# A change to a kernel

A Trainium2 kernel in raw Bass. Each change is traced through the code before it is run; then its result is given, and at the end why.

## The inputs

The reference program's inputs, by name, type and shape:

~~~text
x: float32 [2, 512, 512]
ctx_1024: float32 [2, 1024, 256]
mask_BxS2_bf1: bool [2, 1024]
L0_attn_Wq: float32 [512, 2048]
L0_attn_Wk: float32 [512, 2048]
L0_attn_Wv: float32 [512, 2048]
L0_attn_Wo: float32 [2048, 512]
L0_xattn_Wq: float32 [512, 2048]
L0_xattn_Wk: float32 [256, 2048]
L0_xattn_Wv: float32 [256, 2048]
L0_xattn_Wo: float32 [2048, 512]
L0_xattn_gq: float32 [128]
L0_xattn_gk: float32 [128]
L0_ffn_gate_up_proj: float32 [4, 512, 1024]
L0_ffn_down_proj: float32 [4, 512, 512]
L1_attn_W_K: float32 [16, 128, 512]
L1_attn_W_Q: float32 [16, 128, 512]
L1_attn_W_V: float32 [16, 128, 512]
L1_attn_W_O: float32 [512, 2048]
L1_xattn_Wq: float32 [512, 2048]
L1_xattn_Wk: float32 [256, 1024]
L1_xattn_Wv: float32 [256, 1024]
L1_xattn_Wo: float32 [2048, 512]
L1_ffn_w_gate: float32 [1408, 512]
L1_ffn_w_up: float32 [1408, 512]
L1_ffn_w_down: float32 [512, 1408]
L1_ffn_up_reorder_index: int32 [512]
L1_ffn_down_reorder_index: int32 [1408]
~~~

## The kernel

This version passes the check below. Parts that the changes do not touch are left out, as marked.

~~~python
import numpy as np
import concourse.bass as bass
from concourse import mybir
from contextlib import ExitStack
F32, BF16, U8, I32 = mybir.dt.float32, mybir.dt.bfloat16, mybir.dt.uint8, mybir.dt.int32
ALU = mybir.AluOpType
ACT = mybir.ActivationFunctionType
AX = mybir.AxisListType
B, S, D, H, HD, SC, DC = 2, 512, 512, 16, 128, 1024, 256
P = 128
TOK = B * S
UNITS = B * H
QT = S // P
NT = TOK // P
XC, CC = D // P, DC // P
NEG = -1.0e30
EPS = 1e-5
ISQ = float(1.0 / np.sqrt(HD))
# ... lines 19 to 47 left out
    def before(self, n, qt=0, kinds=("K", "KN", "Q", "QN", "PV", "V")):
# ... lines 49 to 53 left out
FI = 1408
IT = FI // P
STAGES = ["self0", "cross0", "ffn0", "self1", "cross1", "ffn1"]
FP8_MAX = 448.0
BY_ACT = ("K", "Q", "PV", "V")
def build(nc, a, out):
    ctx = ExitStack()
    with ctx:
        def sb(name, shape, dt, where=ctx):
            return where.enter_context(nc.sbuf_tensor(name, shape, dt))
        sem = lambda name: ctx.enter_context(nc.semaphore(name))
        xf = sb("xf", [P, NT, D], F32)
        xT = [sb(f"xT_{s}", [P, XC, TOK], BF16) for s in ("hi", "lo")]
        cT = [sb(f"cT_{s}", [P, CC, B * SC], BF16) for s in ("hi", "lo")]
        oT = [sb(f"oT_{s}", [P, H, TOK], BF16) for s in ("hi", "lo")]
        raw_q = sb("raw_q", [P, 2, 512], F32)
        raw_kv = sb("raw_kv", [P, 2, 1024], F32)
        wq = [sb(f"wq_{s}", [P, 2, XC, HD], BF16) for s in ("hi", "lo")]
        wkv = [sb(f"wkv_{s}", [P, 2, 2 * XC * HD], BF16) for s in ("hi", "lo")]
        ident = sb("ident", [P, P], F32)
        causal_bias = sb("causal_bias", [P, 512], BF16)
        stat = sb("stat", [P, NT, 6], F32)
        mv = sb("mv", [P, NT, 2], F32)
# ... lines 77 to 82 stand in the diff
        ps = ctx.enter_context(nc.psum_tensor("ps", [P, 8, 512], F32))
        S_BANK, T_BANK, M_BANK = 0, 4, 6
        w_in = [sem("w_in0"), sem("w_in1")]
        x_in, const_in, const_ok = sem("x_in"), sem("const_in"), sem("const_ok")
        w_split = sem("w_split")
        pool_seq, dve_seq = sem("pool_seq"), sem("dve_seq")
        job_mm, job_hi, job_lo = sem("job_mm"), sem("job_hi"), sem("job_lo")
        sq_ok, k_log, k_norm, q_norm = sem("sq_ok"), sem("k_log"), sem("k_norm"), sem("q_norm")
        rope_sum, rope_hi, rope_lo = sem("rope_sum"), sem("rope_hi"), sem("rope_lo")
        s_mm, s_max, p_exp, r_inv, p_norm = sem("s_mm"), sem("s_max"), sem("p_exp"), sem("r_inv"), sem("p_norm")
        t_mm, t_hi, t_lo = sem("t_mm"), sem("t_hi"), sem("t_lo")
        y_mm, y_add, ln_var, ln_rstd, ln_x = sem("y_mm"), sem("y_add"), sem("ln_var"), sem("ln_rstd"), sem("ln_x")
        x_mm, x_hi, x_lo = sem("x_mm"), sem("x_hi"), sem("x_lo")
        out_ok = sem("out_ok")
        row_max = sem("row_max")
# ... lines 98 to 108 stand in the diff
        ledger, c = [], dict(job=0, hi=0, lo=CREDIT, sq=0, nrm=0, rope=0, s=0, x=0, split=0, win0=0, win1=0, ln=0, seq=0)
        for L in stages:
            if L is None:
                ledger.append(dict(c))
                c["ln"] += NT
# ... lines 114 to 119 left out
            c["lo"] += L.before(UNITS + 1)
            if L.rms:
                c["sq"] += L.before(UNITS + 1, kinds=("K", "Q"))
# ... lines 123 to 141 left out
        mem = []
        for li, L in enumerate(stages):
            s = ExitStack()
            m = {}
            hl = ("hi", "lo")
            if names[li] == "ffn0":
                m["raw_gu"] = sb("raw_gu", [P, XC, 2 * FFN_I], F32, s)
                m["raw_d"] = sb("raw_d", [P, FFN_I // P, D], F32, s)
                m["gu"] = [sb(f"gu_{k}", [P, 2, XC, 2 * FFN_I], BF16, s) for k in hl]
                m["d"] = [sb(f"d_{k}", [P, 2, FFN_I // P, D], BF16, s) for k in hl]
                m["sg"] = sb("sg", [P, 4, TOK // E], F32, s)
# ... lines 153 to 168 stand in the diff
                m["yt"] = sb("yt", [P, D], F32, s)
                flat0 = oT[0][:, :, :].rearrange("p h n -> p (h n)")
                flat1 = oT[1][:, :, :].rearrange("p h n -> p (h n)")
                m["wT"] = flat0[:, 0:2 * XC * FI].rearrange("p (c i) -> p c i", i=FI)
                m["wdT"] = flat1[:, 0:IT * D].rearrange("p (c i) -> p c i", i=D)
            if L is None:
                s.close()
                mem.append(m)
                continue
            m["q"] = [sb(f"q{li}_{k}", [P, 2, S], BF16, s) for k in hl]
            m["k"] = [sb(f"k{li}_{k}", [P, 2, L.kv], BF16, s) for k in hl]
            m["v"] = [sb(f"v{li}_{k}", [P, 2, L.kt, HD], BF16, s) for k in hl]
            m["p"] = sb(f"p{li}", [P, 2, L.kv], F32, s)
            m["pT"] = [sb(f"pT{li}_{k}", [P, 2, 8, S], BF16, s) for k in hl]
# ... lines 183 to 190 left out
                m["mx"] = sb("mx", [P, 2], F32, s)
# ... lines 192 to 197 left out
            mem.append(m)
        def tiles(name):
            if name == "ffn0":
                return [(4 * b + e, 4 + 2 * (e % 2) + b) for e in range(E) for b in range(B)]
            if name == "ffn1":
                return [(t, 7) for t in range(NT)]
            return [(t, t) for t in range(NT)]
        WJ = [("g", t) for t in range(IT)] + [("u", t) for t in range(IT)] + [("d", t) for t in range(D // P)]
        QJ = WJ + [("x", 0)]
        for t in range(NT):
# ... lines 208 to 218 stand in the diff
                    sp.wait_ge(job_mm, ledger[li]["job"])
                    for e in range(E):
                        if e:
                            sp.wait_ge(gu_lo, e)
                        sp.dma_start(m["raw_gu"][:, :, :], a["gu"][e]).then_inc(gu_in, 16)
                        if e:
                            sp.wait_ge(d_lo, e)
                        sp.dma_start(m["raw_d"][:, :, :], a["down"][e]).then_inc(d_in, 16)
# ... lines 227 to 237 stand in the diff
                c, base = ledger[li], ledger[li]["split"]
                if L.rope:
                    sp.dma_start(mem[li]["cos"][:, :], a["cos"]).then_inc(const_in, 16)
                    sp.dma_start(mem[li]["sin"][:, :], a["sin"]).then_inc(const_in, 16)
                if L.name == "cross0":
                    for k in range(4):
                        sp.wait_ge(w_split, base - 4 + k - 1)
                        sp.dma_start(raw_kv[:, k % 2, :], a["ctxT"][:, k, :]).then_inc(w_in[k % 2], 16)
                cols = 2 * L.chunks * HD
                def qkv(g, j, free):
                    if free is not None:
                        sp.wait_ge(w_split, free)
                    sp.dma_start(raw_q[:, j, :], a["wq" + L.name][bass.ds(2 * g + j, 1), :, :].rearrange("o p n -> p (o n)")).then_inc(w_in[j], 16)
                    if not L.gqa:
                        sp.dma_start(raw_kv[:, j, 0:cols], a["wkv" + L.name][bass.ds(2 * g + j, 1), :, :].rearrange("o p n -> p (o n)")).then_inc(w_in[j], 16)
                    elif j == 0:
                        sp.dma_start(raw_kv[:, j, 0:cols], a["wkv" + L.name][bass.ds(g, 1), :, :].rearrange("o p n -> p (o n)")).then_inc(w_in[j], 16)
                for j in range(2):
                    qkv(0, j, None if li == 0 else base + j - 1)
                if L.rms:
                    sp.wait_ge(ln_x, NT * li)
# ... lines 259 to 273 left out
        def _(pool):
            nseq = [0]
            def own(ins):
                nseq[0] += 1
                ins.then_inc(pool_seq, 1)
                pool.wait_ge(pool_seq, nseq[0])
# ... lines 280 to 288 left out
            def split_item(pairs, waits, item):
# ... lines 290 to 292 left out
                for dst, src in pairs:
                    last = nc.gpsimd.tensor_scalar(dst[0], src, 1.0, 1.0, ALU.mult, ALU.mult)
                last.then_inc(w_hi, 1)
                pool.wait_ge(w_hi, item)
                for dst, src in pairs:
                    last = nc.gpsimd.tensor_tensor(dst[1], src, dst[0], ALU.subtract)
                last.then_inc(w_split, 1)
            def qkv_splitter(li):
                L = stages[li]
                cols = 2 * L.chunks * HD
                def split_qkv(j, value, used, item):
                    pairs = [((wq[0][:, j, :, :].rearrange("p c d -> p (c d)"), wq[1][:, j, :, :].rearrange("p c d -> p (c d)")), raw_q[:, j, :])]
                    if not L.gqa or j == 0:
                        pairs.append(((wkv[0][:, j, 0:cols], wkv[1][:, j, 0:cols]), raw_kv[:, j, 0:cols]))
                    split_item(pairs, [(w_in[j], value)] + ([(job_mm, used)] if used is not None else []), item)
                return split_qkv
            def start_layer(li):
                L, c, m = stages[li], ledger[li], mem[li]
                if L.name == "cross0":
                    for k in range(4):
                        half, chunk = k // 2, k % 2
                        sl = slice(half * SC, (half + 1) * SC)
                        split_item([((cT[0][:, chunk, sl], cT[1][:, chunk, sl]), raw_kv[:, k % 2, :])],
                                   [(w_in[k % 2], c[f"win{k % 2}"] - 32 + 16 * (k // 2 + 1))], c["split"] - 4 + k + 1)
# ... lines 317 to 322 stand in the diff
                    t = tiles(names[li])[k][0]
                    pool.wait_ge(ln_var, c["ln"] + k + 1)
                    own(nc.gpsimd.tensor_scalar(rstd[:, t:t + 1], mv[:, t, 1:2], EPS, None, ALU.add))
                    nc.gpsimd.tensor_tensor(rstd[:, t:t + 1], rstd[:, t:t + 1], half_neg[:, 0:1], ALU.pow).then_inc(ln_rstd, 1)
                if L is not None and L.rms:
                    pool.wait_ge(const_in, 48)
                    nc.gpsimd.tensor_tensor(m["gg"][:, :], m["g"][:, 0:1], m["g"][:, 1:2], ALU.mult).then_inc(const_ok, 1)
                if L is not None and L.masked:
                    pool.wait_ge(const_in, 64)
                    nc.gpsimd.tensor_scalar(m["mb"][:, :, :], m["m8"][:, :, :], -NEG, NEG, ALU.mult, ALU.add).then_inc(const_ok, 1)
                if names[li] == "ffn0":
                    def gu_low(e):
                        pool.wait_ge(gu_hi, e + 1)
                        nc.gpsimd.tensor_tensor(m["gu"][1][:, e % 2, :, :], m["raw_gu"][:, :, :], m["gu"][0][:, e % 2, :, :], ALU.subtract).then_inc(gu_lo, 1)
                    gu_low(0)
                    gu_low(1)
                    for e in range(E + 1):
# ... lines 340 to 342 left out
                            inv_std(2 * e - 2)
                            inv_std(2 * e - 1)
                        if e + 2 < E:
# ... lines 346 to 375 stand in the diff
                    continue
                cols = 2 * L.chunks * HD
                pT = m["pT"]
# ... lines 379 to 381 left out
                def query_norms(n, it, qt, jobs):
                    for x, (kind, _) in enumerate(jobs):
                        if kind == "QN":
                            pool.wait_ge(job_lo, at(lambda n: c["lo"] + L.before(n, qt) + x + 1, n, it))
                            r = m["nq"][:, (n + 1) % 2, :]
                            nc.gpsimd.tensor_tensor(r, r, half_neg[:, 0:QT], ALU.pow).then_inc(q_norm, 1)
                def rope(n, it, qt, jobs):
                    for x, (kind, _) in enumerate(jobs):
# ... lines 390 to 393 left out
                        lo = lambda n: c["lo"] + L.before(n, qt) + x + 1
                        pool.wait_ge(job_hi, at(hi, n, it))
                        nc.gpsimd.tensor_tensor(m["swap"][:, r, :], m["swap"][:, r, :], m["sin"][:, :], ALU.mult).then_inc(rope_mul, 1)
# ... lines 397 to 399 left out
                def unit(n, it):
# ... lines 401 to 405 left out
                    for qt in range(QT):
# ... lines 407 to 410 left out
                        nc.gpsimd.tensor_scalar(m["p"][:, qt % 2, 0:w], m["p"][:, qt % 2, 0:w], ri[:, qt % 2:qt % 2 + 1], 1.0,
                                                ALU.mult, ALU.mult).then_inc(p_norm, 1)
# ... lines 413 to 416 left out
                for qt in range(QT):
                    if L.rope:
                        rope(-1, None, qt, L.jobs(-1, qt))
# ... lines 420 to 435 stand in the diff
            def x_part(n, t, bank):
                act.wait_ge(x_mm, n + 1)
                b, e = t // 4, t % 4
                nc.scalar.activation(xT[0][:, :, b * S + e:(b + 1) * S:4], ps[:, bank, :].rearrange("p (c n) -> p c n", c=XC), ACT.Copy).then_inc(x_hi, 1)
            nc.scalar.preload_act_table_set("natural_log_exp_and_others")
            for t in range(NT):
                x_part(t, t, t)
            for li, L in enumerate(stages):
                c, m = ledger[li], mem[li]
                if L is not None and li:
                    nc.scalar.preload_act_table_set("natural_log_exp_and_others")
                if names[li] == "ffn0":
                    def weights_hi(e):
                        if e >= 2:
                            act.wait_ge(y_mm, c["ln"] + 2 * (e - 1))
                        act.wait_ge(gu_in, 16 * (e + 1))
                        nc.scalar.activation(m["gu"][0][:, e % 2, :, :], m["raw_gu"][:, :, :], ACT.Copy).then_inc(gu_hi, 1)
                        act.wait_ge(d_in, 16 * (e + 1))
                        nc.scalar.activation(m["d"][0][:, e % 2, :, :], m["raw_d"][:, :, :], ACT.Copy).then_inc(d_hi, 1)
                    weights_hi(0)
                    weights_hi(1)
                    for e in range(E + 2):
                        if e < E:
                            for i in range(4):
# ... lines 460 to 462 left out
                                nc.scalar.activation(m["sg"][:, i, :], ps[:, i, 0:TOK // E], ACT.Silu).then_inc(silu_ok, 1)
                            act.wait_ge(prod_ok, 4 * (e + 1))
                            nc.scalar.activation(m["in"][0][:, e % 2, :, :], m["pr"][:, :, :], ACT.Copy).then_inc(inter_hi, 1)
                        if e >= 2:
                            for k in (2 * e - 4, 2 * e - 3):
                                x_part(NT + c["ln"] + k, *tiles("ffn0")[k])
                        if e + 2 < E:
                            weights_hi(e + 2)
                    continue
                if names[li] == "ffn1":
                    for k, (kind, t) in enumerate(QJ):
# ... lines 474 to 483 stand in the diff
                            nc.scalar.activation(m["wT"][:, o:o + XC, t * P:(t + 1) * P], lo[:, 0:XC, :], ACT.Copy).then_inc(q_T, 1)
                        elif kind == "x":
                            nc.scalar.activation(m["qxT"][:, t % 2, :, :], lo[:, 0:XC, :], ACT.Copy).then_inc(q_T, 1)
                        else:
                            dst = m["wdT"][:, :, t * P:(t + 1) * P] if kind == "d" else m["qtT"][:, t % 2, :, :]
                            nc.scalar.activation(dst[:, 0:8, :], lo[:, :, :], ACT.Copy)
                            nc.scalar.activation(dst[:, 8:IT, :], hi[:, 0:IT - 8, :], ACT.Copy).then_inc(q_T, 1)
# ... lines 491 to 497 stand in the diff
                    for x, (kind, half) in enumerate(jobs):
                        if kind not in BY_ACT:
                            continue
                        bank = ps[:, M_BANK + (L.before(n, qt) + x) % 2, :]
                        act.wait_ge(job_mm, at(lambda n: c["job"] + L.before(n, qt) + x + 1, n, it))
                        if kind == "PV":
                            h = at(L.head, n - 1, it)
                            pb = L.batch(n - 1)
                            o = oT[0][:, bass.ds(h, 1), pb * S:(pb + 1) * S]
                            src = bank.rearrange("p (o n) -> p o n", o=1)
                            if L.masked:
                                nc.scalar.activation(o, src, ACT.Copy, scale=m["any"][:, pb:pb + 1]).then_inc(job_hi, 1)
                            else:
                                nc.scalar.activation(o, src, ACT.Copy).then_inc(job_hi, 1)
                        elif kind == "V":
                            nc.scalar.activation(m["v"][0][:, L.kvslot(u), 4 * half:4 * half + 4, :], bank.rearrange("p (t d) -> p t d", d=HD), ACT.Copy).then_inc(job_hi, 1)
                        elif L.rope:
                            r = ("Q", "K").index(kind)
                            nc.scalar.activation(m["swap"][0:64, r, :], bank[64:128, :], ACT.Copy)
                            nc.scalar.activation(m["swap"][64:128, r, :], bank[0:64, :], ACT.Copy).then_inc(job_hi, 1)
# ... lines 518 to 542 left out
                def turned(n, it, qt):
                    for half in range(L.halves):
                        blocks = qt + 1 if L.causal else 4
                        idx = lambda n: c["x"] + (QT * n + qt) * L.halves + half
# ... lines 547 to 571 left out
                        rotated(-1, None, qt, L.jobs(-1, qt))
                    if L.rms:
                        key_norms(-1, None, qt, L.jobs(-1, qt))
                units(act, unit)
# ... lines 576 to 583 stand in the diff
            def own(ins):
                nseq[0] += 1
                ins.then_inc(dve_seq, 1)
                dve.wait_ge(dve_seq, nseq[0])
# ... lines 588 to 590 left out
            def x_part(n, t, bank):
                dve.wait_ge(x_hi, n + 1)
                b, e = t // 4, t % 4
                sl = slice(b * S + e, (b + 1) * S, 4)
# ... lines 595 to 600 stand in the diff
                    t, bank = tiles(names[li])[k]
# ... lines 602 to 608 stand in the diff
                        own(nc.vector.tensor_tensor(xf[:, t, :], m["yt"][:, :], xf[:, t, :], ALU.add))
                    else:
                        own(nc.vector.tensor_tensor(xf[:, t, :], ps[:, bank, :], xf[:, t, :], ALU.add))
                    own(nc.vector.bn_stats(stat[:, t, :], xf[:, t, :]))
                    nc.vector.bn_aggr(mv[:, t, :], stat[:, t, :]).then_inc(ln_var, 1)
                def normalise(k):
                    t = tiles(names[li])[k][0]
                    dve.wait_ge(ln_rstd, c["ln"] + k + 1)
                    dve.wait_ge(ln_var, c["ln"] + k + 1)
                    nc.vector.tensor_scalar(xf[:, t, :], xf[:, t, :], mv[:, t, 0:1], rstd[:, t:t + 1], ALU.subtract, ALU.mult).then_inc(ln_x, 1)
                if names[li] == "ffn0":
                    def down_low(e):
                        dve.wait_ge(d_hi, e + 1)
                        nc.vector.tensor_tensor(m["d"][1][:, e % 2, :, :], m["raw_d"][:, :, :], m["d"][0][:, e % 2, :, :], ALU.subtract).then_inc(d_lo, 1)
                    down_low(0)
                    down_low(1)
                    for e in range(E + 2):
                        if e < E:
                            for i in range(4):
# ... lines 628 to 631 left out
                                nc.vector.tensor_tensor(m["pr"][:, i, :], ps[:, i, TOK // E:2 * TOK // E], m["sg"][:, i, :], ALU.mult).then_inc(prod_ok, 1)
                            dve.wait_ge(inter_hi, e + 1)
                            nc.vector.tensor_tensor(m["in"][1][:, e % 2, :, :], m["pr"][:, :, :], m["in"][0][:, e % 2, :, :], ALU.subtract).then_inc(inter_lo, 1)
                        if e >= 2:
                            for k in (2 * e - 4, 2 * e - 3):
                                x_part(NT + c["ln"] + k, *tiles("ffn0")[k])
                        if 1 <= e <= E:
                            residual(2 * e - 2)
                            residual(2 * e - 1)
                            normalise(2 * e - 2)
                            normalise(2 * e - 1)
                        if e + 2 < E:
# ... lines 644 to 682 stand in the diff
                    residual(NT - 1)
                    normalise(NT - 1)
                    continue
                def job_parts(n, it, qt, jobs):
                    u = n + 1
                    for x, (kind, half) in enumerate(jobs):
                        bank = ps[:, M_BANK + (L.before(n, qt) + x) % 2, :]
                        acts = sum(k in BY_ACT for k, _ in jobs[:x + 1])
# ... lines 691 to 694 left out
                        if kind == "PV":
# ... lines 696 to 698 left out
                            src = bank.rearrange("p (o n) -> p o n", o=1)
                            if L.masked:
                                nc.vector.scalar_tensor_tensor(out=o, in0=src, scalar=m["any"][:, pb:pb + 1], in1=hi, op0=ALU.mult, op1=ALU.subtract).then_inc(job_lo, 1)
# ... lines 702 to 728 left out
                def turned(n, it, qt):
                    for half in range(L.halves):
                        blocks = qt + 1 if L.causal else 4
                        idx = lambda n: c["x"] + (QT * n + qt) * L.halves + half
# ... lines 733 to 736 left out
                def scores(n, it, qt):
# ... lines 738 to 742 left out
                    if L.causal:
                        ins = nc.vector.tensor_tensor_reduce(in1=causal_bias[:, 512 - w:512], scale=-ISQ, op0=ALU.add, **kw)
                    elif L.masked:
                        ins = nc.vector.tensor_tensor_reduce(in1=m["mb"][:, L.batch(n), :], scale=-ISQ, op0=ALU.add, **kw)
                    else:
# ... lines 748 to 754 left out
                        ins = nc.vector.tensor_scalar(nb[:, qt % 2:qt % 2 + 1], m["mx"][:, qt % 2:qt % 2 + 1], -1.0, None, ALU.mult)
# ... lines 756 to 773 left out
                if L.masked:
                    dve.wait_ge(const_in, 64)
                    nc.vector.tensor_reduce(m["any"][:, :], m["m8"][:, :, :], AX.X, ALU.max).then_inc(const_ok, 1)
                    dve.wait_ge(const_ok, 7)
                for qt in range(QT):
                    job_parts(-1, None, qt, L.jobs(-1, qt))
                    if L.rope:
                        rotated(-1, None, qt, L.jobs(-1, qt))
                units(dve, unit)
# ... lines 783 to 794 stand in the diff
            def three(o, l, r, first, last):
                nc.tensor.matmul(o, l(0), r(0), start=first, stop=False)
                nc.tensor.matmul(o, l(0), r(1), start=False, stop=False)
                return nc.tensor.matmul(o, l(1), r(0), start=False, stop=last)
            def turn_x(t, bank):
                for ch in range(XC):
                    last = nc.tensor.transpose(ps[:, bank, ch * P:ch * P + P], xf[:, t, ch * P:ch * P + P], ident[:, :])
                last.then_inc(x_mm, 1)
# ... lines 803 to 806 left out
            for li, L in enumerate(stages):
                c, m = ledger[li], mem[li]
                if names[li] == "ffn0":
                    pe.wait_ge(x_lo, c["ln"] + NT)
                    n = TOK // E
                    for e in range(E + 2):
                        if e < E:
                            pe.wait_ge(gu_lo, e + 1)
                            for i in range(4):
                                if e:
                                    pe.wait_ge(prod_ok, 4 * (e - 1) + i + 1)
                                for part in range(2):
                                    for ch in range(XC):
                                        o = part * FFN_I + i * P
                                        last = three(ps[:, i, part * n:part * n + n], lambda k: m["gu"][k][:, e % 2, ch, o:o + P],
                                                     lambda k: xT[k][:, ch, e:TOK:E], ch == 0, ch == XC - 1)
                                last.then_inc(gu_mm, 1)
                        if e >= 2:
                            for k in (2 * e - 4, 2 * e - 3):
                                pe.wait_ge(ln_x, c["ln"] + k + 1)
                                turn_x(*tiles("ffn0")[k])
                        if 1 <= e <= E:
                            pe.wait_ge(inter_lo, e)
                            pe.wait_ge(d_lo, e)
                            if e >= 3:
                                pe.wait_ge(x_lo, NT + c["ln"] + 2 * (e - 2))
                            for b in range(B):
                                bank = tiles("ffn0")[2 * e - 2 + b][1]
                                for i in range(4):
                                    last = three(ps[:, bank, :], lambda k: m["in"][k][:, (e - 1) % 2, i, b * P:b * P + P], lambda k: m["d"][k][:, (e - 1) % 2, i, :], i == 0, i == 3)
                                last.then_inc(y_mm, 1)
                    continue
                if names[li] == "ffn1":
# ... lines 840 to 860 stand in the diff
                    def up(t):
                        turn_q(QN[("x", t)])
                        pe.wait_ge(q_T, QN[("x", t)] + 1)
                        for part, done in ((0, fg_mm), (1, fu_mm)):
                            if t:
                                pe.wait_ge(row_y if part else g_ok, t)
                            for n, (lo, hi) in enumerate(CH):
                                for ch in range(XC):
                                    last = nc.tensor.matmul(ps[:, 3 * part + n, 0:hi - lo], m["qxT"][:, t % 2, ch, :], m["wT"][:, part * XC + ch, lo:hi], start=ch == 0, stop=ch == XC - 1)
                            last.then_inc(done, 1)
                    up(0)
                    up(1)
                    for t in range(NT):
                        turn_q(QN[("t", t)])
                        pe.wait_ge(q_T, QN[("t", t)] + 1)
                        for i in range(IT):
                            last = nc.tensor.matmul(ps[:, 7, :], m["qtT"][:, t % 2, i, :], m["wdT"][:, i, :], start=i == 0, stop=i == IT - 1)
                        last.then_inc(y_mm, 1)
# ... lines 879 to 881 left out
                src = xT if L.chunks == XC else cT
                def job(n, it, qt, x, kind, half):
# ... lines 884 to 891 left out
                    if kind == "Q":
                        for ch in range(XC):
                            last = three(bank, lambda k: wq[k][:, j, ch, :], lambda k: xT[k][:, ch, b * S:(b + 1) * S], ch == 0, ch == XC - 1)
                    elif kind == "K":
                        o = b * span + half * 512
                        for ch in range(L.chunks):
                            last = three(bank, lambda k: w(k, 0, ch), lambda k: src[k][:, ch, o:o + 512], ch == 0, ch == L.chunks - 1)
                    elif kind == "V":
                        for t in range(4):
                            o = b * span + half * 512 + t * P
                            for ch in range(L.chunks):
                                last = three(bank[:, t * P:t * P + P], lambda k: src[k][:, ch, o:o + P], lambda k: w(k, 1, ch), ch == 0, ch == L.chunks - 1)
                    elif kind == "KN":
                        pe.wait_ge(sq_ok, at(lambda n: c["sq"] + 3 * (n + 1) + half + 1, n, it))
                        last = nc.tensor.matmul(bank, ones[:, :], m["sq"][:, :], start=True, stop=True)
                    elif kind == "QN":
                        pe.wait_ge(sq_ok, at(lambda n: c["sq"] + 3 * (n + 1) + 3, n, it))
                        for q in range(QT):
                            last = nc.tensor.matmul(bank[:, q:q + 1], m["sq"][:, q * P:q * P + P], ones[:, 0:1], start=True, stop=True)
                    else:
                        v, pT = L.kvslot(n - 1), (n - 1) % 2
                        pe.wait_ge(t_lo, at(lambda n: CREDIT + c["x"] + QT * n * L.halves, n, it))
                        for kt in range(L.kt):
                            q0 = kt * P if L.causal else 0
                            last = three(bank[:, q0:S], lambda k: m["v"][k][:, v, kt, :], lambda k: m["pT"][k][:, pT, kt, q0:S], kt == 0, kt == L.kt - 1)
                    last.then_inc(job_mm, 1)
                def turn(n, it, qt):
                    pe.wait_ge(p_norm, at(lambda n: c["s"] + QT * n + qt + 1, n, it))
                    for half in range(L.halves):
                        idx = lambda n: c["x"] + (QT * n + qt) * L.halves + half
                        pe.wait_ge(t_lo, at(lambda n: CREDIT + idx(n) - 1, n, it))
                        for k in range(qt + 1 if L.causal else 4):
                            kk = (4 * half + k) * P
                            last = nc.tensor.transpose(ps[:, T_BANK + idx(n) % 2, k * P:k * P + P], m["p"][:, qt % 2, kk:kk + P], ident[:, :])
                        last.then_inc(t_mm, 1)
                def unit(n, it):
                    for qt in range(QT):
# ... lines 929 to 933 left out
                        for half in range(L.halves):
                            w = P * (qt + 1) if L.causal else 512
                            last = three(ps[:, S_BANK + 2 * (qt % 2) + half, 0:w], lambda k: m["q"][k][:, n % 2, qt * P:qt * P + P],
# ... lines 937 to 950 left out
                for qt in range(QT):
                    for x, (kind, half) in enumerate(L.jobs(UNITS, qt)):
                        job(UNITS, None, qt, x, kind, half)
                pe.wait_ge(job_lo, c["lo"] + L.before(UNITS + 1))
                def project(t, h, first, last):
                    b, e = t // 4, t % 4
                    cols = slice(b * S + e, (b + 1) * S, 4)
                    return three(ps[:, t, :], lambda k: oT[k][:, h, cols], lambda k: m["pT"][k][:, h // 8, h % 8, :], first, last)
# ... lines 959 to 962 left out
                pe.wait_ge(w_split, c["split"] + 2 * H)
                for t in range(NT + 2):
                    if t < NT:
# ... lines 966 to 972 stand in the diff
    import numpy as _np
    import concourse.bacc as _bacc
    from concourse import mybir as _mybir
# ... lines 976 to 981 left out
    def kv(k, v):
        k = _np.concatenate([k, v], axis=2)
        return k.reshape(k.shape[0], P, -1)
    flat = lambda q: q.reshape(q.shape[0], P, -1)
# ... lines 986 to 1020 left out
~~~

## The check

Each version is built for the chip and then run in the instruction-level simulator with its race detector on. The run must end, and the outputs must be finite and agree with the reference within bounds. A version can fail by a data race, a semaphore race, a deadlock, NaN or inf, wrong values, a read of memory that it has not written, or a refusal by the build. The simulator fills memory that was never written with NaN and refuses most reads of bytes that still belong to an earlier tile. The race detector takes semaphore waits and drains, with what follows from them, as order. Queue order serves between TensorE's matmuls and transposes, except in the row-tile case below; on another engine it does not order a compute instruction's write after an earlier compute instruction's read, whatever the distance. It also counts as data races, when nothing orders them, two engines on one PSUM bank and 32-partition quadrant, reads included; two matmuls from different row tiles of one tiling mode into one bank and quadrant; and two Pool instructions in which different Q7 cores both read or both write the same 16 partitions, the cores being counted from each operand's start partition. A wait on an engine's compute instruction covers its earlier compute instructions. Most reads of SBUF or PSUM bytes last written under another tensor's name are refused, padding included.

## Change 1, to the kernel above

~~~diff
--- before.py
+++ after.py
@@ -77,6 +77,8 @@
         rstd = sb("rstd", [P, NT], F32)
         half_neg = sb("half_neg", [P, QT], F32)
         ones = sb("ones", [P, P], F32)
+        idx = sb("idx", [P, IT], I32)
+        q_max, q_inv, q_scale = (sb(x, [P, 48], F32) for x in ("q_max", "q_inv", "q_scale"))
         nb = sb("nb", [P, 2], F32)
         rs = sb("rs", [P, 2], F32)
         ri = sb("ri", [P, 2], F32)
@@ -98,11 +100,11 @@
         w_hi, rope_mul = sem("w_hi"), sem("rope_mul")
         gu_in, d_in, gu_hi, d_hi, gu_lo, d_lo = (sem(x) for x in ("gu_in", "d_in", "gu_hi", "d_hi", "gu_lo", "d_lo"))
         gu_mm, silu_ok, prod_ok, inter_hi, inter_lo = (sem(x) for x in ("gu_mm", "silu_ok", "prod_ok", "inter_hi", "inter_lo"))
-        idx_in, row_in0, row_in1, rowd_in, row_y, q_m, q_w, q_ok, q_mm, q_T, diag_ok, diag_mm, diag_cp = (
-            sem(x) for x in ("idx_in", "row_in0", "row_in1", "rowd_in", "row_y", "q_m", "q_w", "q_ok", "q_mm", "q_T", "diag_ok", "diag_mm", "diag_cp"))
+        idx_in, rowd_in, row_y, q_m, q_w, q_ok, q_mm, q_T, diag_ok, diag_mm, diag_cp = (
+            sem(x) for x in ("idx_in", "rowd_in", "row_y", "q_m", "q_w", "q_ok", "q_mm", "q_T", "diag_ok", "diag_mm", "diag_cp"))
         fg_mm, fu_mm, g_ok, gs_ok, fs_ok, fy_ok = (sem(x) for x in ("fg_mm", "fu_mm", "g_ok", "gs_ok", "fs_ok", "fy_ok"))
         idb_ok = sem("idb_ok")
-        row_in = [row_in0, row_in1]
+        row_in = [sem(f"row_in{i}") for i in range(4)]
         by_name = {L.name: L for L in LAYERS}
         names = STAGES
         stages = [by_name.get(n) for n in names]
@@ -153,16 +155,11 @@
                 m["pr"] = sb("pr", [P, 4, TOK // E], F32, s)
                 m["in"] = [oT[k][:, 0:2, :].rearrange("p s (i n) -> p s i n", n=TOK // E) for k in range(2)]
             if names[li] == "ffn1":
-                m["idx"] = sb("idx", [P, IT], I32, s)
                 m["row"] = sb("row", [P, 2, FI], F32, s)
                 m["M"] = sb("M", [P, 2, FI], F32, s)
                 m["Q"] = sb("Q", [P, 2, FI], BF16, s)
                 m["SG"] = sb("SG", [P, 2, FI], F32, s)
                 m["sB"] = sb("sB", [P, 2 * FI + D], F32, s)
-                m["diag"] = sb("diag", [P, 2, P], F32, s)
-                m["mx"] = sb("mxq", [P, 64], F32, s)
-                m["r"] = sb("rq", [P, 64], F32, s)
-                m["sc"] = sb("scq", [P, 64], F32, s)
                 m["qxT"] = sb("qxT", [P, 2, XC, P], BF16, s)
                 m["qtT"] = sb("qtT", [P, 2, IT, P], BF16, s)
                 m["idb"] = sb("idb", [P, P], BF16, s)
@@ -208,11 +205,26 @@
             QJ += ([("x", t + 1)] if t + 1 < NT else []) + [("t", t)]
         QN = {j: k for k, j in enumerate(QJ)}
         width = lambda kind: FI if kind in ("d", "t") else D
+        GU = 2 * IT
+        def quant_buffers(k):
+            m, kind = mem[names.index("ffn1")], QJ[k][0]
+            w = width(kind)
+            if k < GU:
+                flat = [t[:, :, :].rearrange("p c n -> p (c n)") for t in (xT[0], xT[1], cT[0])]
+                slot = slice(k % 4 * D, k % 4 * D + D)
+                rows, consts = (m[x][:, :, :].rearrange("p s n -> p (s n)")[:, slot] for x in ("row", "M"))
+                return rows, consts, flat[k // 8][:, k % 8 * D:k % 8 * D + D], k - 3
+            return m["row"][:, k % 2, 0:w], m["M"][:, k % 2, 0:w], m["Q"][:, k % 2, 0:w], max(GU, k - 1)
+        def diag(k):
+            flat = [cT[1][:, :, :].rearrange("p c n -> p (c n)")] + [t[:, :, :].rearrange("p c n -> p (c n)") for t in wkv]
+            t, o = (flat[0], k) if k < 16 else (flat[1 + (k - 16) // 8], (k - 16) % 8)
+            return t.bitcast(F32)[:, o * P:o * P + P]
         CH = [(0, 512), (512, 1024), (1024, FI)]
         block = ctx.enter_context(nc.Block())
         @block.sync
         def _(sp):
             sp.dma_start(xf[:, :, :], a["x"].rearrange("b (p e) d -> p b e d", e=4)).then_inc(x_in, 16)
+            sp.dma_start(idx[:, :], a["didx"]).then_inc(idx_in, 16)
             for li, L in enumerate(stages):
                 if names[li] == "ffn0":
                     m = mem[li]
@@ -227,11 +239,9 @@
                     continue
                 if names[li] == "ffn1":
                     m = mem[li]
-                    sp.wait_ge(ln_x, NT * li)
-                    sp.dma_start(m["idx"][:, :], a["didx"]).then_inc(idx_in, 16)
                     for t in range(D // P):
                         k = QN[("d", t)]
-                        sp.wait_ge(q_ok, k - 1)
+                        sp.wait_ge(q_ok, quant_buffers(k)[3])
                         sp.dma_start(m["row"][:, k % 2, :], a["wdown"][t * P:(t + 1) * P, :]).then_inc(rowd_in, 16)
                         sp.wait_ge(rowd_in, 16 * (t + 1))
                     continue
@@ -317,6 +327,17 @@
                 split_qkv = qkv_splitter(li)
                 for j in range(2):
                     split_qkv(j, c[f"win{j}"] + (32 if j == 0 or not L.gqa else 16), c["job"] if li else None, c["split"] + j + 1)
+            def gather(k):
+                kind, t = QJ[k]
+                nc.gpsimd.indirect_dma_start(out=quant_buffers(k)[0], out_offset=None, in_=a["wgate" if kind == "g" else "wup"],
+                                             in_offset=bass.IndirectOffsetOnAxis(ap=idx[:, t:t + 1].bitcast(mybir.dt.uint32), axis=0)).then_inc(row_in[k % 4], 16)
+            def round_rows(k):
+                y, M, q, _ = quant_buffers(k)
+                pool.wait_ge(q_m, k + 1)
+                nc.gpsimd.tensor_tensor(q, y, M, ALU.subtract).then_inc(q_ok, 1)
+                if k + 4 < GU:
+                    pool.wait_ge(q_ok, k + 1)
+                    gather(k + 4)
             for li, L in enumerate(stages):
                 c, m = ledger[li], mem[li]
                 def inv_std(k):
@@ -346,30 +367,21 @@
                             gu_low(e + 2)
                     continue
                 if names[li] == "ffn1":
-                    pool.wait_ge(idx_in, 16)
+                    pool.wait_ge(q_ok, GU)
                     nc.gpsimd.tensor_scalar(m["idb"][:, :], ident[:, :], 1.0, 1.0, ALU.mult, ALU.mult).then_inc(idb_ok, 1)
-                    def gather(k):
+                    for k in range(GU, len(QJ)):
                         kind, t = QJ[k]
-                        nc.gpsimd.indirect_dma_start(out=m["row"][:, k % 2, 0:D], out_offset=None, in_=a["wgate" if kind == "g" else "wup"],
-                                                     in_offset=bass.IndirectOffsetOnAxis(ap=m["idx"][:, t:t + 1].bitcast(mybir.dt.uint32), axis=0)).then_inc(row_in[k % 2], 16)
-                    gather(0)
-                    gather(1)
-                    for k, (kind, t) in enumerate(QJ):
-                        w = width(kind)
-                        y, M = m["row"][:, k % 2, 0:w], m["M"][:, k % 2, 0:w]
                         if kind == "t":
                             for u in ([0, 1] if t == 0 else [t + 1] if t + 1 < NT else []):
                                 pool.wait_ge(fs_ok, u + 1)
                                 nc.gpsimd.tensor_tensor(m["SG"][:, u % 2, :], m["SG"][:, u % 2, :], m["sB"][:, FI:2 * FI], ALU.mult).then_inc(gs_ok, 1)
+                        y, M, q, _ = quant_buffers(k)
                         pool.wait_ge(q_m, k + 1)
                         nc.gpsimd.tensor_tensor(y, y, M, ALU.add).then_inc(q_w, 1)
-                        if k >= 2:
+                        if k >= GU + 2:
                             pool.wait_ge(q_mm, k - 1)
-                        pool.wait_ge(q_w, k + 1)
-                        nc.gpsimd.tensor_tensor(m["Q"][:, k % 2, 0:w], y, M, ALU.subtract).then_inc(q_ok, 1)
-                        if k + 2 < 2 * IT:
-                            pool.wait_ge(q_ok, k + 1)
-                            gather(k + 2)
+                        pool.wait_ge(q_w, k - GU + 1)
+                        nc.gpsimd.tensor_tensor(q, y, M, ALU.subtract).then_inc(q_ok, 1)
                         if kind == "t" and t:
                             inv_std(t - 1)
                     inv_std(NT - 1)
@@ -420,16 +432,27 @@
                     if L.rms:
                         query_norms(-1, None, qt, L.jobs(-1, qt))
                 units(pool, unit)
+                last_attention = names[li + 1:li + 2] == ["ffn1"]
                 for slot in range(2):
                     n_pv = c["job"] + (L.before(UNITS) if slot == 0 else L.before(UNITS + 1))
                     pool.wait_ge(job_mm, n_pv)
+                    if last_attention and slot == 1:
+                        pool.wait_ge(idx_in, 16)
+                        for k in range(4):
+                            gather(k)
                     for k in range(8):
                         h, j = 8 * slot + k, k % 2
                         win = c[f"win{j}"] + 16 * (H // 2) * (1 if L.gqa and j == 1 else 2) + 16 * (h // 2 + 1)
                         split_item([((pT[0][:, slot, k, :], pT[1][:, slot, k, :]), raw_q[:, j, :])], [(w_in[j], win)], c["split"] + H + h + 1)
+                        if last_attention and slot == 1:
+                            round_rows(k)
                 if li + 1 < len(stages) and stages[li + 1] is not None:
                     start_layer(li + 1)
+                rows = iter(range(8, GU))
                 for t in range(NT):
+                    if last_attention:
+                        for k in [k for k, _ in zip(rows, range(2))]:
+                            round_rows(k)
                     inv_std(t)
         @block.scalar
         def _(act):
@@ -474,10 +497,10 @@
                         if kind == "t":
                             for u in ([0, 1] if t == 0 else [t + 1] if t + 1 < NT else []):
                                 act.wait_ge(g_ok, u + 1)
-                                sx = m["sc"][:, QN[("x", u)]:QN[("x", u)] + 1]
+                                sx = q_scale[:, QN[("x", u)]:QN[("x", u)] + 1]
                                 nc.scalar.activation(m["SG"][:, u % 2, :], m["SG"][:, u % 2, :], ACT.Silu, scale=sx).then_inc(fs_ok, 1)
                         act.wait_ge(q_mm, k + 1)
-                        lo = ps[:, 6, :].bitcast(BF16).rearrange("p (c n) -> p c n", n=P)
+                        lo = ps[:, 6 + (k % 2 if k < GU else 0), :].bitcast(BF16).rearrange("p (c n) -> p c n", n=P)
                         hi = ps[:, 7, :].bitcast(BF16).rearrange("p (c n) -> p c n", n=P)
                         if kind in "gu":
                             o = XC if kind == "u" else 0
@@ -491,7 +514,7 @@
                         if kind in "gud":
                             act.wait_ge(diag_mm, k + 1)
                             o = {"g": 0, "u": FI, "d": 2 * FI}[kind] + t * P
-                            nc.scalar.activation(m["sB"][:, o:o + P], ps[:, 5, 0:P], ACT.Copy).then_inc(diag_cp, 1)
+                            nc.scalar.activation(m["sB"][:, o:o + P], ps[:, 4 + k % 2, 0:P], ACT.Copy).then_inc(diag_cp, 1)
                     continue
                 def job_parts(n, it, qt, jobs):
                     b, u = L.batch(n + 1), n + 1
@@ -576,8 +599,9 @@
                 turned(UNITS - 1, None, QT - 1)
                 for qt in range(QT):
                     job_parts(UNITS, None, qt, L.jobs(UNITS, qt))
-                for t in range(NT):
-                    x_part(NT * (li + 1) + t, t, t)
+                if names[li + 1:li + 2] != ["ffn1"]:
+                    for t in range(NT):
+                        x_part(NT * (li + 1) + t, t, t)
         @block.vector
         def _(dve):
             nseq = [0]
@@ -595,6 +619,41 @@
                 nc.vector.tensor_tensor(xT[1][:, :, sl], ps[:, bank, :].rearrange("p (c n) -> p c n", c=XC), xT[0][:, :, sl], ALU.subtract).then_inc(x_lo, 1)
             for t in range(NT):
                 x_part(t, t, t)
+            def quantise(k):
+                (kind, t), m = QJ[k], mem[names.index("ffn1")]
+                (y, M, _, free), col = quant_buffers(k), slice(k, k + 1)
+                if free > 0:
+                    dve.wait_ge(q_ok, free)
+                if kind in "gu":
+                    dve.wait_ge(row_in[k % 4], 16 * (k // 4 + 1))
+                elif kind == "d":
+                    dve.wait_ge(rowd_in, 16 * (t + 1))
+                elif kind == "t":
+                    if t == 0:
+                        dve.wait_ge(diag_cp, len(WJ))
+                    for u in ([0, 1] if t == 0 else [t + 1] if t + 1 < NT else []):
+                        dve.wait_ge(fg_mm, u + 1)
+                        if u >= 2:
+                            dve.wait_ge(row_y, u - 1)
+                        nc.vector.tensor_tensor(m["SG"][:, u % 2, :], ps[:, 0:3, :].rearrange("p a n -> p (a n)")[:, 0:FI], m["sB"][:, 0:FI], ALU.mult).then_inc(g_ok, 1)
+                    dve.wait_ge(fu_mm, t + 1)
+                    dve.wait_ge(gs_ok, t + 1)
+                    sx = q_scale[:, QN[("x", t)]:QN[("x", t)] + 1]
+                    nc.vector.scalar_tensor_tensor(out=y, in0=ps[:, 3:6, :].rearrange("p a n -> p (a n)")[:, 0:FI], scalar=sx, in1=m["SG"][:, t % 2, :], op0=ALU.mult, op1=ALU.mult).then_inc(row_y, 1)
+                    dve.wait_ge(row_y, t + 1)
+                src = xf[:, t, :] if kind == "x" else y
+                own(nc.vector.tensor_reduce(q_max[:, col], src, AX.X, ALU.max, apply_absolute_value=True))
+                nc.vector.tensor_scalar(q_scale[:, col], q_max[:, col], 1.0 / FP8_MAX, None, ALU.mult)
+                own(nc.vector.reciprocal(q_inv[:, col], q_max[:, col]))
+                own(nc.vector.tensor_scalar(y, src, q_inv[:, col], FP8_MAX, ALU.mult, ALU.mult))
+                own(nc.vector.tensor_scalar(M.bitcast(I32), y.bitcast(I32), 0x7F800000, None, ALU.bitwise_and))
+                if kind in "gu":
+                    own(nc.vector.tensor_scalar(M, M, 2.0 ** -6, 1.5 * 2.0 ** 20, ALU.max, ALU.mult))
+                    nc.vector.tensor_tensor(y, y, M, ALU.add).then_inc(q_m, 1)
+                else:
+                    nc.vector.tensor_scalar(M, M, 2.0 ** -6, 1.5 * 2.0 ** 20, ALU.max, ALU.mult).then_inc(q_m, 1)
+                if kind in "gud":
+                    nc.vector.tensor_scalar(diag(k), ident[:, :], q_scale[:, col], None, ALU.mult).then_inc(diag_ok, 1)
             for li, L in enumerate(stages):
                 c, m = ledger[li], mem[li]
                 def residual(k):
@@ -602,7 +661,7 @@
                     dve.wait_ge(y_mm, c["ln"] + k + 1)
                     if names[li] == "ffn1":
                         n = QN[("t", t)]
-                        ins = nc.vector.scalar_tensor_tensor(out=m["yt"][:, :], in0=ps[:, bank, :], scalar=m["sc"][:, n:n + 1], in1=m["sB"][:, 2 * FI:2 * FI + D],
+                        ins = nc.vector.scalar_tensor_tensor(out=m["yt"][:, :], in0=ps[:, bank, :], scalar=q_scale[:, n:n + 1], in1=m["sB"][:, 2 * FI:2 * FI + D],
                                                              op0=ALU.mult, op1=ALU.mult)
                         ins.then_inc(fy_ok, 1)
                         dve.wait_ge(fy_ok, k + 1)
@@ -644,39 +703,9 @@
                             down_low(e + 2)
                     continue
                 if names[li] == "ffn1":
-                    for k, (kind, t) in enumerate(QJ):
-                        w = width(kind)
-                        y, M, col = m["row"][:, k % 2, 0:w], m["M"][:, k % 2, 0:w], slice(k, k + 1)
-                        if k >= 2:
-                            dve.wait_ge(q_ok, k - 1)
-                        if kind in "gu":
-                            dve.wait_ge(row_in[k % 2], 16 * (k // 2 + 1))
-                        elif kind == "d":
-                            dve.wait_ge(rowd_in, 16 * (t + 1))
-                        elif kind == "t":
-                            if t == 0:
-                                dve.wait_ge(diag_cp, len(WJ))
-                            for u in ([0, 1] if t == 0 else [t + 1] if t + 1 < NT else []):
-                                dve.wait_ge(fg_mm, u + 1)
-                                if u >= 2:
-                                    dve.wait_ge(row_y, u - 1)
-                                nc.vector.tensor_tensor(m["SG"][:, u % 2, :], ps[:, 0:3, :].rearrange("p a n -> p (a n)")[:, 0:FI], m["sB"][:, 0:FI], ALU.mult).then_inc(g_ok, 1)
-                            dve.wait_ge(fu_mm, t + 1)
-                            dve.wait_ge(gs_ok, t + 1)
-                            sx = m["sc"][:, QN[("x", t)]:QN[("x", t)] + 1]
-                            nc.vector.scalar_tensor_tensor(out=y, in0=ps[:, 3:6, :].rearrange("p a n -> p (a n)")[:, 0:FI], scalar=sx, in1=m["SG"][:, t % 2, :], op0=ALU.mult, op1=ALU.mult).then_inc(row_y, 1)
-                            dve.wait_ge(row_y, t + 1)
-                        src = xf[:, t, :] if kind == "x" else y
-                        own(nc.vector.tensor_reduce(m["mx"][:, col], src, AX.X, ALU.max, apply_absolute_value=True))
-                        nc.vector.tensor_scalar(m["sc"][:, col], m["mx"][:, col], 1.0 / FP8_MAX, None, ALU.mult)
-                        own(nc.vector.reciprocal(m["r"][:, col], m["mx"][:, col]))
-                        own(nc.vector.tensor_scalar(y, src, m["r"][:, col], FP8_MAX, ALU.mult, ALU.mult))
-                        own(nc.vector.tensor_scalar(M.bitcast(I32), y.bitcast(I32), 0x7F800000, None, ALU.bitwise_and))
-                        nc.vector.tensor_scalar(M, M, 2.0 ** -6, 1.5 * 2.0 ** 20, ALU.max, ALU.mult).then_inc(q_m, 1)
-                        if kind in "gud":
-                            if k >= 2:
-                                dve.wait_ge(diag_mm, k - 1)
-                            nc.vector.tensor_scalar(m["diag"][:, k % 2, :], ident[:, :], m["sc"][:, col], None, ALU.mult).then_inc(diag_ok, 1)
+                    for k in range(GU, len(QJ)):
+                        kind, t = QJ[k]
+                        quantise(k)
                         if kind == "t" and t:
                             residual(t - 1)
                             normalise(t - 1)
@@ -783,12 +812,18 @@
                 turned(UNITS - 1, None, QT - 1)
                 for qt in range(QT):
                     job_parts(UNITS, None, qt, L.jobs(UNITS, qt))
+                last_attention = names[li + 1:li + 2] == ["ffn1"]
+                if last_attention:
+                    for k in range(11):
+                        quantise(k)
                 for k in range(NT + 3):
+                    if last_attention and 11 + k < GU:
+                        quantise(11 + k)
                     if k < NT:
                         residual(k)
                     if 0 <= k - 1 < NT:
                         normalise(k - 1)
-                    if 0 <= k - 3 < NT:
+                    if 0 <= k - 3 < NT and not last_attention:
                         x_part(NT * (li + 1) + k - 3, k - 3, k - 3)
         @block.tensor
         def _(pe):
@@ -840,21 +875,24 @@
                     def turn_q(k):
                         kind, t = QJ[k]
                         pe.wait_ge(q_ok, k + 1)
-                        if k:
+                        banks = [6, 7] if k >= GU else [6 + k % 2]
+                        if k >= GU:
                             pe.wait_ge(q_T, k)
+                        elif k >= 2:
+                            pe.wait_ge(q_T, k - 1)
                         if kind == "t" and t:
                             pe.wait_ge(fy_ok, t)
                         for blk in range(width(kind) // P):
-                            bank = ps[:, 6 + blk // 8, :].bitcast(BF16)
-                            last = nc.tensor.transpose(bank[:, blk % 8 * P:blk % 8 * P + P], m["Q"][:, k % 2, blk * P:blk * P + P], m["idb"][:, :])
+                            bank = ps[:, banks[blk // 8], :].bitcast(BF16)
+                            last = nc.tensor.transpose(bank[:, blk % 8 * P:blk % 8 * P + P], quant_buffers(k)[2][:, blk * P:blk * P + P], m["idb"][:, :])
                         last.then_inc(q_mm, 1)
                         if kind in "gud":
                             pe.wait_ge(diag_ok, k + 1)
-                            if k:
-                                pe.wait_ge(diag_cp, k)
-                            nc.tensor.matmul(ps[:, 5, 0:P], ones[:, :], m["diag"][:, k % 2, :], start=True, stop=True).then_inc(diag_mm, 1)
+                            if k >= 2:
+                                pe.wait_ge(diag_cp, k - 1)
+                            nc.tensor.matmul(ps[:, 4 + k % 2, 0:P], ones[:, :], diag(k), start=True, stop=True).then_inc(diag_mm, 1)
                     pe.wait_ge(idb_ok, 1)
-                    pe.wait_ge(x_lo, c["ln"] + NT)
+                    pe.wait_ge(ln_var, c["ln"])
                     for k in range(len(WJ)):
                         turn_q(k)
                     pe.wait_ge(diag_cp, len(WJ))
@@ -966,7 +1004,7 @@
                         for h in range(8, H):
                             last = project(t, h, False, h == H - 1)
                         last.then_inc(y_mm, 1)
-                    if t >= 2:
+                    if t >= 2 and names[li + 1:li + 2] != ["ffn1"]:
                         pe.wait_ge(ln_x, c["ln"] + t - 1)
                         turn_x(t - 2, t - 2)
 def kernel(**inputs):
~~~

### Trace

1. The diff, hunk by hunk.
 - `idx`, `q_max`, `q_inv` and `q_scale` become kernel-wide tensors.
 - `row_in` becomes four semaphores.
 - ffn1 loses `idx`, `diag`, `mx`, `r` and `sc`.
 - New helpers `quant_buffers` and `diag` use ffn1's `row` and `M`, plus `xT`, `cT` and `wkv`.
 - SP loads `idx` at the start, and the `d` loads wait `quant_buffers(k)[3]`.
 - Pool gets `gather` and `round_rows`. Its ffn1 loop starts at `GU`, after a `q_ok` wait. The first 22 items move into the last attention's output projection.
 - ACT reads banks 6/7 and 4/5 alternately and skips the last `x_part`.
 - DVE gets `quantise`, run 11 times and then once per k among the residuals.
 - PE alternates banks, waits `ln_var`, and drops the last `turn_x`.

2. Extents. `IT` = 1408/128 = 11, so `GU` = 22. Each of xT[0], xT[1] and cT[0] has 4096 elements per partition, which is eight slots of 512. k = 21 takes cT[0] slot 5. `row` and `M` hold 2816 floats, and four slots take 2048. `diag` puts k 0..15 in cT[1] (2048 floats, 16×128), k 16..23 in wkv[0], whose 2048 bf16 columns are 1024 floats, or eight slots, and k 24 and 25 in wkv[1]. `len(QJ)` = 22+4+16 = 42, below the 48 columns. All fit.

3. Are the borrowed bytes still live at k = 0? Pool waits `pool.wait_ge(job_mm, n_pv)` with `L.before(UNITS + 1)` before the first gathers. That covers every Q, K, V, score and PV matmul, hence the reads of xT, cT, wkv, q, k and v. By the printed order, the slots used early, bytes 0..8192 and 11264..19456, fall on q, k and v, not on pT, where the projection weights live. DVE's `quantise(0)` waits `row_in[0]`, which follows that same Pool wait. Closed by the `job_mm` wait.

4. `idx`: SP writes it once, and Pool waits `idx_in` 16 before `gather(0)`. `nc.gpsimd.indirect_dma_start` is the engine the Trainium skill's DMA page names for indirect transfers. Closed.

5. `quantise(k)` on DVE. For k = 0..3, `free` is at most 0, so no wait. k = 4 waits `q_ok` 1, the release of slot 0, and then `row_in[0]` 32. `own` orders the maximum, reciprocal, scale and mask. The add into y signals `q_m` after the own-ed M. The Vector page warns that same-engine read-after-write needs a semaphore, and these waits supply it. Each `row_in[k%4]` has one gather in flight, because `gather(k+4)` follows `q_ok` k+1. Closed.

6. Pool during the second slot's splits: `round_rows(k)` for k = 0..7. k = 0 waits `q_m` 1, raises `q_ok` to 1, waits 1 and issues gather 4. k = 7 raises `q_ok` to 8 and issues gather 11. Does DVE get that far? It runs 0..10 before any residual, and `quantise(10)` needs `q_ok` 7 and gather 10, issued after k = 6. Sound.

7. Then comes the loop `rows = iter(range(8, GU))` with `for k in [k for k, _ in zip(rows, range(2))]`. How many elements does each pass take from `rows`? `zip` asks its first iterator before its second.
 - t = 0: takes 8 with 0, takes 9 with 1, then takes 10 from `rows` and finds `range(2)` exhausted. The list is [8, 9], and 10 has been consumed.
 - t = 1: [11, 12], and 13 is lost.
 - t = 2: [14, 15], and 16 is lost.
 - t = 3: [17, 18], and 19 is lost.
 - t = 4: [20, 21], then `rows` ends.
 - t = 5..7: nothing.
 The rounds for k = 10, 13, 16 and 19 are never emitted.

8. Counts at t = 0. k = 8 waits `q_m` 9, makes `q_ok` 9 and issues gather 12. k = 9 makes `q_ok` 10 and issues gather 13. `inv_std(0)` needs `ln_var` from `residual(0)`, which DVE reaches after `quantise(11)`. That one waits `q_ok` 8 and `row_in[3]` 48 (gathers 3, 7, 11), all met. `y_mm` comes from the projection, whose weights are all split. Pool reaches t = 1.

9. At t = 1, k = 11: `pool.wait_ge(q_m, 12)` is met by `quantise(11)`. The subtract raises `q_ok` from 10 to 11. Since 15 < 22, `pool.wait_ge(q_ok, k + 1)` asks for 12. Can another instruction supply the twelfth? Every printed `q_ok` increment belongs to Pool, either in `round_rows` or in the ffn1 loop, and all remaining ones are behind this wait. Pool stops for ever.

10. The other engines. DVE runs `quantise(12)` with gather 12 and `q_ok` 9, and `quantise(13)` with gather 13 and `q_ok` 10. `quantise(14)` waits `q_ok` 11, which is met, and `row_in[2]` 64. That needs gathers 2, 6, 10 and 14, but gather 14 belongs to the missing `round_rows(10)`. DVE stops as well. PE waits `idb_ok` 1 ahead of its `turn_q` loop, and SP waits `q_ok` 22. Even without Pool's own stop, the total would be 8 + 10 = 18, short of the 22 asked before `idb`.

11. Does a race come before the stop? The rounds that do run write xT[0] k 0..7 and xT[1] slots 0, 1 and 3 after the `job_mm` wait. Projection reads oT and pT, which are distinct. `idb` would overlay pT's last weights, but its write lies past the stuck wait and behind all eight `inv_std`. The new PE bank pairs are used only in ffn1, past the `ln_var` wait. No unordered pair shows.

12. Forecast: the iterator loses every third item, and Pool then waits for its own missing increment at k = 11. This is certain on every schedule and no earlier fault was found, so a deadlock is expected.

Verdict before the run: it deadlocks (chance of passing: 2 in 100).

### Result

The version deadlocked.

~~~text
DeadlockException: Deadlock detected!
simulate(): machine quiescent with 17 timeline(s) still parked — deadlock:
  core 0 I-14979: parked on SemWait { wait: SyncWait { sync_type: semaphore, id: 166, ant_name: Some("idb_ok"), wait_mode: sem_ge_imm, wait_value: Some(1), wait_reg: None }, receive_overhead_ns: 12 }
  core 0 I-1800: parked on SemWait { wait: SyncWait { sync_type: semaphore, id: 154, ant_name: Some("q_ok"), wait_mode: sem_ge_imm, wait_value: Some(12), wait_reg: None }, receive_overhead_ns: 8 }
  core 0 I-346: parked on SemWait { wait: SyncWait { sync_type: semaphore, id: 154, ant_name: Some("q_ok"), wait_mode: sem_ge_imm, wait_value: Some(22), wait_reg: None }, receive_overhead_ns: 0 }
  core 0 I-3801: parked on SemWait { wait: SyncWait { sync_type: semaphore, id: 155, ant_name: Some("q_mm"), wait_mode: sem_ge_imm, wait_value: Some(1), wait_reg: None }, receive_overhead_ns: 8 }
[cut]
~~~

## Trying a fix

Steps 7 to 9 found this: I-1800, parked on q_ok 12, fits Pool at round_rows(11) after the loss of k = 10; I-346 parks on q_ok 22. The message is cut. A repair must round each of 8..21 once, and never ask for a quantise that DVE runs behind a pending inv_std.

~~~diff
--- before.py
+++ after.py
@@ -452,7 +452,9 @@
                 for t in range(NT):
                     if last_attention:
-                        for k in [k for k, _ in zip(rows, range(2))]:
-                            round_rows(k)
+                        round_rows(next(rows))
                     inv_std(t)
+                if last_attention:
+                    for k in rows:
+                        round_rows(k)
         @block.scalar
         def _(act):
~~~

Pass t rounds 8+t; 16..21 follow. quantise(11+t) needs gather 11+t, from round 7+t, already issued; quantise(8+t) never waits for inv_std(t). Two rounds a pass would park at round_rows(17): quantise(17) follows normalise(4), which needs inv_std(4) behind that round. Rounds total 8+8+6 = 22, releasing `idb`. The remaining risk is ffn1, not yet reached, with its overlays and new banks; its counts hold, so a pass is likely. Chance of passing: 85 in 100.

The patched version passed the check.

The run confirms that the patched version ends, race-free and within bounds in the simulator; it was not run on a chip. The patch cures the fault: 8 to 21 are each rounded once. Against the change's intended two rounds a pass, rounds 9 to 21 come behind more of the `inv_std` calls in Pool's order, 16 to 21 behind `inv_std(7)`. The claim that two rounds a pass would park was not run.

## Why change 1 failed

Two rules decide the case. By Python's `zip`, the first iterator is asked first, so one that is shared across passes loses an item whenever the second ends. By the semaphore count, a threshold that no reachable instruction can supply is never met.

Before the change one loop, `for k, (kind, t) in enumerate(QJ)`, visited every item on Pool, so neither the list nor its count could come up short.

A chip would hang too; the Trainium skill's page on debugging hangs lists an unsatisfiable set of semaphore waits as a cause.

The trace in hindsight. Steps 7 and 9 decided it.

Step 10 is false in "`quantise(14)` waits `q_ok` 11, which is met, and `row_in[2]` 64": DVE stops earlier, in `normalise(1)` at k = 2, because `inv_std(1)` lies behind Pool's stuck round 11.

Step 3 rested on the omitted close and on an unprinted `L.kv`; the patched version shows no fault there under this check.

To carry over. When work is split across loop trips through a shared iterator, list the items each trip really takes, since `zip` with that iterator first loses one item when the other iterator ends before it. Then compare the pace with the other engine's order, because a complete list can still wait on work issued too late.
